# A change to a kernel

A Trainium2 kernel in raw Bass. Each change is traced through the code before it is run; then its result is given, and at the end why.

## The inputs

From the reference program:

~~~python
kernel_name = 'mk_vit_tower_d1_tok_img1024_r4_b172aa'
~~~

The reference program's inputs, by name, type and shape:

~~~text
x: float32 [8, 256, 256, 1]
L0_tok_Wa: float32 [1024, 1]
L0_tok_ba: float32 [1]
L0_tok_Wd1: float32 [3072, 3]
L0_tok_bd1: float32 [3]
L0_tok_Wd2: float32 [12288, 3]
L0_tok_bd2: float32 [3]
L0_tok_Wd3: float32 [49152, 3]
L0_tok_bd3: float32 [3]
L0_attn_A: float32 [64]
L0_attn_Wb: float32 [256, 64]
L0_attn_bb: float32 [64]
L0_attn_Wc: float32 [64, 256]
L0_attn_bc: float32 [256]
L0_attn_Wd: float32 [256, 256]
L0_attn_bd: float32 [256]
L0_attn_Wdelta: float32 [256, 64]
L0_attn_bdelta: float32 [64]
L0_ffn_clip_x: float32 [1]
L0_ffn_clip_down: float32 [1]
L0_ffn_w_gate: float32 [704, 256]
L0_ffn_w_up: float32 [704, 256]
L0_ffn_w_down: float32 [256, 704]
~~~

## The kernel

This version passes the check below. Parts that the changes do not touch are left out, as marked.

~~~python
from contextlib import ExitStack
import concourse.bass as bass
from concourse import mybir
def build_tower(nc, x, dot_weights, mixer_weights, channel_params, row_params, gate_rows, up_rows, down_rows, out):
    fp32, bf16, i16 = mybir.dt.float32, mybir.dt.bfloat16, mybir.dt.int16
    ALU, ACT, AX = mybir.AluOpType, mybir.ActivationFunctionType, mybir.AxisListType
    ABSMAX = bass.bass_isa.ReduceOp.absmax
    P = 128
    IMAGES, T, C, _ = x.shape
    HALVES = 2
    B = IMAGES // HALVES
    S = P // B
    R = T // S
    CH = C // P
    HID = P // 2
    INTER = down_rows.shape[2] - HID
    NT = INTER // P
    REST = INTER - NT * P
    TILES = NT + 1
    BLK = 512
    NBLK = HALVES * P * R // BLK
    TPB = BLK // P
    PAIR = B // 2 * T
    QMAX = 127.0
    EPS = 1e-5
    NW = 10
    A_, V_, H_, D_ = range(4)
    REF_ORDER = (H_, V_, D_)
    with ExitStack() as ctx:
        def sb(name, shape, dt=fp32):
            return ctx.enter_context(nc.sbuf_tensor(name, shape, dt))
        def sem(name):
            return ctx.enter_context(nc.semaphore(name))
        class Arena:
            def __init__(self, name, floats):
                self.tensor, self.floats, self.at = sb(name, [P, floats]), floats, 0
            def take(self, shape, dt=fp32, size=4):
# ... lines 38 to 47 left out
                sizes = dict(zip(names, shape[1:]))
                return v.rearrange(f"p ({' '.join(names)}) -> p {' '.join(names)}", **sizes) if len(names) > 1 else v
            def clear(self):
                self.at = 0
# ... lines 52 to 54 left out
        state_mem = Arena("state_mem", (7 * HALVES + 4 + 2 * HALVES) * PAIR)
# ... lines 56 to 136 left out
        diag = sb("diag", [P, CH, P])
        dn_row = sb("dn_row", [P, C])
        out_row = sb("out_row", [P, C])
        sig = sb("sig", [P, 3, 2])
        xmax = sb("xmax", [P, 3])
# ... lines 142 to 148 left out
        xq = state_mem.take([P, HALVES, R, C], bf16, 2)
        xqT = state_mem.take([P, NBLK, CH, BLK], bf16, 2)
        NU = NBLK * NT + NBLK // 2
        SIL, UPS = 5, 2
        silu = state_mem.take([P, SIL, BLK])
        early.clear()
        act = early.take([P, NU, BLK])
        amax = sb("amax", [P, NU // 2])
        amaxg = sb("amaxg", [P, NU // 2])
        amax1 = sb("amax1", [P, 1])
        ascale = sb("ascale", [P, 1])
        ainv = sb("ainv", [P, 1])
        raw.clear()
        act_i = raw.take([P, NU, BLK], i16, 2)
        up_s = raw.take([P, UPS, BLK])
        middle.clear()
        act_q = middle.take([P, NU, BLK], bf16, 2)
        WARM = (14, 20, 31, 6)
        NPAIR = HALVES * R // 2
        state_mem.clear()
        scaled = state_mem.take([P, 4, 2 * C])
        early.clear()
        res = early.take([P, NPAIR, 2 * C])
        bank = [ctx.enter_context(nc.psum_tensor(f"bank{n}", [P, 512], fp32)) for n in range(8)]
        OWN = [4, 0]
        def own(half, k):
            return bank[OWN[half] + k]
        def xq_bank(k, c):
            n = 6 + c if k == 0 else 6 + (k + 1) % 2
            at = 0 if k == 0 else c * BLK
            return bank[n][:, :].bitcast(bf16)[:, at:at + BLK]
        def down_bank(n, i):
            return bank[0 if (n, i) == (NPAIR - 1, 1) else n]
        x_in = [sem(f"x_in{n}") for n in range(3)]
        wT_in = sem("wT_in")
# ... lines 184 to 187 left out
        dve_seq, act_seq = sem("dve_seq"), sem("act_seq")
# ... lines 189 to 209 left out
        xqT_dve_ready, up_out, pool_act_ready = sem("xqT_dve_ready"), sem("up_out"), sem("pool_act_ready")
        acti_ready, actq_ready = sem("acti_ready"), sem("actq_ready")
        down_done, scaled_ready, res_ready = sem("down_done"), sem("scaled_ready"), sem("res_ready")
        dve_res_ready, stored = sem("dve_res_ready"), sem("stored")
        class Steps:
            def __init__(self, engine, semaphore):
                self.engine, self.semaphore, self.n = engine, semaphore, 0
            def mark(self, instruction):
                self.n += 1
                instruction.then_inc(self.semaphore, 1)
                return self.n
            def wait(self, n):
                self.engine.wait_ge(self.semaphore, n)
            def link(self, instruction):
                self.wait(self.mark(instruction))
        units = []
        for k in range(NBLK):
            units += [(t, k, None) for t in range(NT)]
            if k % 2:
                units.append((NT, k - 1, k))
        unit_of = {}
        for u, (t, k0, k1) in enumerate(units):
            unit_of[t, k0] = u
            if k1 is not None:
                unit_of[t, k1] = u
        UNITS_BY_BLOCK = [sum(1 for _, k0, k1 in units if max(k0, k1 or 0) <= k) for k in range(NBLK)]
        QUANT_ORDER, BLOCK_DONE = [], {}
        for k in range(NBLK):
            if k % 2 == 0:
                QUANT_ORDER.append(unit_of[NT, k])
            QUANT_ORDER += [unit_of[t, k] for t in range(NT)]
            BLOCK_DONE[k] = len(QUANT_ORDER)
        ROUND_ON_DVE = QUANT_ORDER[0:6:2] + QUANT_ORDER[6::3]
        POOL_PAIRS = (0, 1, 2, 3, 4)
        POOL_UNITS = (1, 3, 5, 7, 9, 11, 13, 15, 17, 19)
        def pool_units(n):
            return sum(1 for u in range(n) if u in POOL_UNITS)
        def dve_units(n):
            return n - pool_units(n)
        block = ctx.enter_context(nc.Block())
        @block.sync
        def _(sp_eng):
# ... lines 252 to 263 left out
            on_dve = 0
            for n in range(NPAIR):
                for cut in ((slice(0, 2 * C),) if n < NPAIR - 1 else (slice(0, C), slice(C, 2 * C))):
                    if n in POOL_PAIRS:
                        sp_eng.wait_ge(res_ready, POOL_PAIRS.index(n) + 1)
                    else:
                        on_dve += 1
                        sp_eng.wait_ge(dve_res_ready, on_dve)
                    sp_eng.dma_start(ov[n // (R // 2)][n % (R // 2)][:, cut], res[:, n, cut]).then_inc(stored, 16)
            sp_eng.wait_ge(stored, 16 * (NPAIR + 1))
        @block.gpsimd
        def _(pool):
            seq = Steps(pool, pool_seq)
            seq.mark(nc.gpsimd.memset(ident[:, :], 0.0))
            seq.link(nc.gpsimd.memset(ones[:, :], 1.0))
            nc.gpsimd.affine_select(out=ident[:, :], in_=ident[:, :], compare_op=ALU.not_equal, fill=1.0, base=0,
# ... lines 280 to 285 left out
            seq.link(nc.gpsimd.memset(strip_mask[:, :, :], 0.0))
            for level, (lo, hi) in enumerate(((0, 3), (3, 6), (6, NW))):
                for b in range(B):
                    step = seq.mark(nc.gpsimd.affine_select(
                        out=strip_mask[:, lo:hi, :], in_=strip_mask[:, lo:hi, :], compare_op=ALU.not_equal,
                        fill=0.5 ** (level + 1), base=-S * b, pattern=[[0, hi - lo], [-1, S]], channel_multiplier=1))
                    seq.wait(step)
            seq.mark(nc.gpsimd.memset(minus_half[:, :], -0.5))
            for k, scale in enumerate((0.25, 0.0625, 0.015625, 0.015625)):
                seq.mark(nc.gpsimd.memset(level_scale[:, k:k + 1], scale))
            seq.mark(nc.gpsimd.memset(ones3[:, :], 1.0))
            seq.link(nc.gpsimd.memset(restart[:, :], 1.0))
            seq.link(nc.gpsimd.memset(restart[:, 0:PAIR:T], 0.0))
# ... lines 299 to 312 left out
            for k in range(3):
                seq.link(nc.gpsimd.tensor_scalar(bsel[:, k, :], bpart[:, k, :], row_of3[:, k:k + 1], None, ALU.mult))
            seq.link(nc.gpsimd.tensor_tensor(bsel[:, 0, :], bsel[:, 0, :], bsel[:, 1, :], ALU.add))
            nc.gpsimd.tensor_tensor(bias3[:, :], bsel[:, 0, :], bsel[:, 2, :], ALU.add).then_inc(bias3_ready, 1)
            def inverse_std(n):
                norm, half = divmod(n, HALVES)
                pool.wait_ge(var_ready, n + 1)
                nc.gpsimd.tensor_tensor(rstd[:, norm, half, :], var[:, norm, half, :], minus_half[:, :],
                                        ALU.pow).then_inc(rstd_ready, 1)
# ... lines 322 to 324 left out
            nc.gpsimd.partition_all_reduce(gmax[:, :], xmax[:, :], P, ABSMAX).then_inc(gmax_ready, 1)
            for m, u in enumerate(POOL_UNITS):
                pool.wait_ge(silu_ready, u + 1)
                pool.wait_ge(up_out, m + 1)
                nc.gpsimd.tensor_tensor(act[:, u, :], up_s[:, m % UPS, :], silu[:, u % SIL, :],
                                        ALU.mult).then_inc(pool_act_ready, 1)
            pool.wait_ge(amax_ready, NU // 2)
            nc.gpsimd.partition_all_reduce(amaxg[:, :], amax[:, :], P, ABSMAX).then_inc(amaxg_ready, 1)
            for n in POOL_PAIRS:
# ... lines 334 to 339 left out
        def _(pe):
            def transpose(dst, src, eye):
                return nc.tensor.transpose(dst, src, eye)
            def keep_warm(count, into):
                for _ in range(count):
                    nc.tensor.matmul(into[:, :], ident16[:, :], restart[:, 0:PAIR // 2].bitcast(bf16), start=True, stop=True)
            def bands_transposed(half):
                pieces = [band[0][:, half, b, r * P:(r + 1) * P] for b in REF_ORDER for r in range(4)]
                pieces += [band[1][:, half, b, :] for b in REF_ORDER]
                pieces += [band[2][:, half, :, :].rearrange("p b n -> p (b n)")]
                for n, piece in enumerate(pieces):
                    if n == 0:
                        pe.wait_ge(bands[half], 1)
# ... lines 353 to 359 left out
            def dots(half):
                lg = own(half, 0)
                pe.wait_ge(wT_in, 16)
                for b in range(3):
                    pe.wait_ge(bT_ready[half], b + 1)
                    for r in range(4):
                        nc.tensor.matmul(lg[:, 0:3 * S], bandT[:, half, 4 * b + r, :],
                                         wT1[:, b, :, r::4], start=(b + r == 0), stop=(b == 2 and r == 3))
                pe.wait_ge(bT_ready[half], 4)
                for b in range(3):
# ... lines 370 to 373 left out
            def logits(half):
                if half == 0:
                    pe.wait_ge(rows_sem, 16)
                    pe.wait_ge(consts, 1)
                pe.wait_ge(part_ready, half + 1)
                lz = own(half, 0)[:, NW * S:NW * S + NW]
                nc.tensor.matmul(lz, same_image[:, :], part[:, half, :], start=True, stop=False)
                nc.tensor.matmul(lz, ones[0:1, :], bias10, start=False, stop=True).then_inc(logits_done, 1)
            def ffn_weights_transposed():
                for n in range(36):
# ... lines 384 to 390 left out
                    if kind < 2:
                        src = (wg_q, wu_q)[kind][:, t, c * P:(c + 1) * P]
                    else:
                        src = wdn_q[:, c, t * P:(t + 1) * P]
                    dst = own(0, n // 8 % 4)[:, :].bitcast(bf16)[:, (n % 8) * P:(n % 8 + 1) * P]
# ... lines 396 to 404 left out
            def xn_transposed(half, g):
                for c in range(CH):
                    for i in range(4):
                        r = 4 * g + i
                        if half == 1 and r >= R - 2:
                            pe.wait_ge(xn_late_ready, r - R + 3)
                        else:
                            pe.wait_ge(xn_ready, half * R + r + 1)
                        last = transpose(own(half, 2 * g + c)[:, i * P:(i + 1) * P],
                                         xn[:, half, r, c * P:(c + 1) * P], ident[:, :])
                    last.then_inc(xnT_psum, 1)
            def projections(half):
                if half == 0:
                    pe.wait_ge(mixer_in, 16)
                pe.wait_ge(xnT_ready, 4 * half + 4)
                for k, w in enumerate((wdel_t, wb_t)):
                    for pair in range(2):
                        for c in range(CH):
                            last = nc.tensor.matmul(own(half, k)[pair * HID:(pair + 1) * HID, :], w[:, c, :],
                                                    xnT[:, half, c, pair * PAIR:(pair + 1) * PAIR],
                                                    start=(c == 0), stop=(c == CH - 1))
                    last.then_inc(proj_done, 1)
            MIX = [2, 3, 0, 1]
            def mix_direct(half, banks):
                for n in banks:
                    if n == 2:
                        pe.wait_ge(relu_ready, half + 1)
                    if n == 3:
                        pe.wait_ge(bbar_ready, half + 1)
                    for i in range(2):
                        for c in range(CH):
                            nc.tensor.matmul(own(half, MIX[n])[:, i * C:(i + 1) * C], xnT[:, half, c, 2 * n + i::R],
                                             wd_t[:, c, :], start=(i == 0 and c == 0), stop=False,
                                             skip_group_check=True)
            def mix_state(half, banks):
# ... lines 440 to 451 left out
            def xq_transposed(k):
# ... lines 453 to 459 left out
                for c in range(CH):
                    dst = xq_bank(k, c)
                    for i in range(TPB):
                        half, r = divmod(k * TPB + i, R)
                        last = transpose(dst[:, i * P:(i + 1) * P],
                                         xq[:, half, r, c * P:(c + 1) * P], ident16[:, :])
                    if c == CH - 1 or k == 0:
                        last.then_inc(xqT_psum, 1)
            def gate_up(u):
# ... lines 469 to 474 left out
                for kind, done in ((0, gate_done), (1, up_done)):
                    if u >= 3:
                        if kind == 0:
                            pe.wait_ge(silu_ready, u - 2)
                        elif u - 3 in POOL_UNITS:
                            pe.wait_ge(up_out, pool_units(u - 2))
                        else:
                            pe.wait_ge(act_ready, dve_units(u - 2))
                    dst = bank[2 * (u % 3) + kind]
                    for n, k in enumerate((k0,) if k1 is None else (k0, k1)):
                        for c in range(CH):
                            w = wqT[:, 12 * kind + 2 * t + c, :]
                            if k1 is None:
                                last = nc.tensor.matmul(dst[:, :], w, xqT[:, k, c, :], start=(c == 0), stop=(c == CH - 1))
                            else:
                                last = nc.tensor.matmul(dst[n * REST:(n + 1) * REST, :], w[:, 0:REST],
                                                        xqT[:, k, c, :], start=(c == 0), stop=(c == CH - 1))
                    last.then_inc(done, 1)
            wdT = wqT[:, 24:36, :].rearrange("p (t c) n -> p t (c n)", c=CH)
            def down_tile(n, i, t, start, stop):
                k = 2 * n // TPB
                q = (2 * n + i) % TPB
                rows = slice(0, P) if t < NT else slice((k % 2) * REST, (k % 2 + 1) * REST)
                return nc.tensor.matmul(down_bank(n, i)[:, i * C:(i + 1) * C],
                                        act_q[rows, unit_of[t, k], q * P:(q + 1) * P], wdT[rows, t, :],
                                        start=start, stop=stop, skip_group_check=True)
            def down_first_block():
                for m, t in enumerate((NT, *range(NT))):
                    pe.wait_ge(actq_ready, m + 1)
                    for n in range(TPB // 2):
                        for i in range(2):
                            last = down_tile(n, i, t, start=(m == 0 and i == 0), stop=(m == NT))
                        if m == NT:
                            last.then_inc(down_done, 1)
            def down(n):
                pe.wait_ge(actq_ready, BLOCK_DONE[2 * n // TPB])
                for i in range(2):
                    if (n, i) == (NPAIR - 1, 1):
                        pe.wait_ge(scaled_ready, 1)
                    for t in range(TILES):
                        last = down_tile(n, i, t, start=(t == 0), stop=(t == NT))
                    if i == 1 or n == NPAIR - 1:
                        last.then_inc(down_done, 1)
            pe.wait_ge(ident_ready, 1)
            pe.wait_ge(x_in[0], 16)
# ... lines 520 to 545 left out
            xq_transposed(0)
            for k in range(NBLK):
                first = UNITS_BY_BLOCK[k - 1] if k else 0
                for u in range(first, UNITS_BY_BLOCK[k]):
                    if u == first + 2 and k + 1 < NBLK:
                        xq_transposed(k + 1)
                    gate_up(u)
            keep_warm(WARM[2], bank[7])
            down_first_block()
            for n in range(TPB // 2, NPAIR):
                down(n)
        @block.scalar
        def _(sc):
            seq = Steps(sc, act_seq)
            def coefficients():
                sc.wait_ge(col_in, 16)
                seq.mark(nc.scalar.activation(acol[:, 3:4], cols[:, 0:1], ACT.Relu))
                seq.link(nc.scalar.activation(acol[:, 0:1], cols[:, 0:1], ACT.Abs))
                seq.link(nc.scalar.activation(acol[:, 1:2], acol[:, 0:1], ACT.Exp, scale=-1.0))
                nc.scalar.activation(sig[:, 0, :], cols[:, 3:5], ACT.Exp, scale=-1.0).then_inc(clip_e, 1)
                nc.scalar.activation(acol[:, 2:3], acol[:, 1:2], ACT.Ln, bias=1.0).then_inc(acol_a, 1)
            def bands_out(half, groups):
                for g in groups:
                    sc.wait_ge(bT_psum[half], g + 1)
                    nc.scalar.activation(bandT[:, half, 4 * g:4 * g + 4, :].rearrange("p n q -> p (n q)"),
                                         own(half, g)[:, :], ACT.Copy).then_inc(bT_ready[half], 1)
            def softmax_exp(half):
                sc.wait_ge(z_ready, half + 1)
                nc.scalar.activation(ez[:, half, :], zc[:, half, :], ACT.Exp).then_inc(ez_ready, 1)
            def scale_vertical(half):
                sc.wait_ge(wts_ready, half + 1)
                for n in (2, 1, 0):
                    nc.scalar.activation(vband[n][:, half, :], band[n][:, half, V_, :], ACT.Copy,
                                         scale=wts[:, half, 3 * n + 1:3 * n + 2]).then_inc(v_ready, 1)
            def quantise_weights(kind):
                if kind == 0:
                    sc.wait_ge(winv_ready, 1)
                if kind < 2:
                    for t in range(TILES):
                        last = nc.scalar.activation((wg_i, wu_i)[kind][:, t, :], (wg_f, wu_f)[kind][:, t, :], ACT.Copy,
                                                    scale=winv[:, kind, t:t + 1])
                else:
                    for c in range(CH):
                        last = nc.scalar.activation(wdn_i[:, c, :], wdn_f[:, c, :], ACT.Copy, scale=winv[:, 2, c:c + 1])
                last.then_inc(wi_ready, 1)
            def ffn_weights_out(groups):
                for g in groups:
                    n = min(8, 36 - 8 * g)
                    sc.wait_ge(wqT_psum, g + 1)
                    nc.scalar.activation(wqT[:, 8 * g:8 * g + n, :].rearrange("p n q -> p (n q)"),
                                         own(0, g % 4)[:, :].bitcast(bf16)[:, 0:n * P], ACT.Copy).then_inc(wqT_ready, 1)
                if 4 in groups:
                    sc.wait_ge(dn_psum, 1)
                    nc.scalar.activation(dn_row[:, :], own(0, 1)[:, 0:C], ACT.Copy).then_inc(wqT_ready, 1)
            def normalise(norm, half, rows):
                sc.wait_ge(nmr_ready, norm * HALVES + half + 1)
                for r in rows:
                    nc.scalar.activation(xn[:, half, r, :], h[:, half, r, :], ACT.Identity,
                                         bias=nmr[:, norm, half, r:r + 1],
                                         scale=rstd[:, norm, half, r:r + 1]).then_inc(xn_ready, 1)
            def xn_out(half):
                for g in range(2):
                    for c in range(CH):
                        k = 2 * g + c
                        sc.wait_ge(xnT_psum, 4 * half + k + 1)
                        dst = xnT[:, half, c, :].rearrange("p (q r) -> p r q", r=R)[:, 4 * g:4 * g + 4, :]
                        nc.scalar.activation(dst, own(half, k)[:, :].rearrange("p (r q) -> p r q", r=4),
                                             ACT.Copy).then_inc(xnT_ready, 1)
            def softplus(half):
                sc.wait_ge(proj_done, 2 * half + 1)
                step = seq.mark(nc.scalar.activation(za[:, half, :], own(half, 0)[:, :], ACT.Abs, bias=cols[:, 2:3]))
                nc.scalar.activation(relu[:, half, :], own(half, 0)[:, :], ACT.Relu, bias=cols[:, 2:3]).then_inc(relu_ready, 1)
                seq.wait(step)
                seq.link(nc.scalar.activation(za[:, half, :], za[:, half, :], ACT.Exp, scale=-1.0))
                nc.scalar.activation(sp[:, half, :], za[:, half, :], ACT.Ln, bias=1.0).then_inc(sp_ready, 1)
            def decay_rate(half):
                sc.wait_ge(delta_ready, half + 1)
                if half == 0:
                    sc.wait_ge(acol_ready, 1)
                nc.scalar.activation(rate[:, :], delta[:, :], ACT.Copy, scale=acol[:, 4:5]).then_inc(rate_ready, 1)
            def decays(half):
                sc.wait_ge(alog_ready, half + 1)
                v = lambda t: t[:, half, :].rearrange("p (a t) -> p a t", t=T)
                nc.scalar.activation(v(edn)[:, :, 1:T], v(alog)[:, :, 0:T - 1], ACT.Exp, scale=-1.0).then_inc(edn_ready, 1)
                nc.scalar.activation(eup[:, half, :], alog[:, half, :], ACT.Exp).then_inc(eup_ready, 1)
# ... lines 631 to 658 left out
            def xq_out(k):
                sc.wait_ge(xqT_psum, k + 2)
                nc.scalar.activation(xqT[:, k, :, :].rearrange("p c t -> p (c t)"),
                                     bank[6 + (k + 1) % 2][:, :].bitcast(bf16), ACT.Copy).then_inc(xqT_ready, 1)
            sc.wait_ge(xinv_ready, 1)
            nc.scalar.activation(xq_i[:, 0, TPB:R, :], xn[:, 0, TPB:R, :], ACT.Copy, scale=xinv[:, :]).then_inc(xqi_ready, 1)
            sc.wait_ge(xqT_psum, 1)
            nc.scalar.activation(xqT[:, 0, 0, :], xq_bank(0, 0), ACT.Copy).then_inc(xqT_ready, 1)
            sc.wait_ge(gscale_ready, 1)
            for u, (t, k0, k1) in enumerate(units):
                if u - 2 in UNITS_BY_BLOCK[0:2]:
                    xq_out(2 + UNITS_BY_BLOCK.index(u - 2))
                sc.wait_ge(gate_done, u + 1)
                if u >= SIL:
                    if u - SIL in POOL_UNITS:
                        sc.wait_ge(pool_act_ready, pool_units(u - SIL + 1))
                    else:
                        sc.wait_ge(act_ready, dve_units(u - SIL + 1))
                nc.scalar.activation(silu[:, u % SIL, :], bank[2 * (u % 3)][:, :], ACT.Silu,
# ... lines 678 to 685 left out
            sc.wait_ge(ainv_ready, 1)
            for u in QUANT_ORDER:
                if u not in ROUND_ON_DVE:
                    nc.scalar.activation(act_i[:, u, :], act[:, u, :], ACT.Copy, scale=ainv[:, :]).then_inc(acti_ready, 1)
        @block.vector
        def _(dve):
            seq = Steps(dve, dve_seq)
            tt, ts, stt = nc.vector.tensor_tensor, nc.vector.tensor_scalar, nc.vector.scalar_tensor_tensor
            def analyse_level(n, half):
                rows, width = R >> n, C >> (n + 1)
                lh = lohi[n]
                if n == 0:
                    src = xt[:, half, :, :]
                    for q in range(2 if half == 0 else 1):
                        dve.wait_ge(x_in[q if half == 0 else 2], 16)
                        rr = slice(q * R // 2, (q + 1) * R // 2) if half == 0 else slice(0, R)
                        tt(lh[:, 0, rr, :], src[:, rr, 0::2], src[:, rr, 1::2], ALU.add)
                        step = seq.mark(tt(lh[:, 1, rr, :], src[:, rr, 0::2], src[:, rr, 1::2], ALU.subtract))
                else:
                    src = band[n - 1][:, half, A_, :].rearrange("p (r c) -> p r c", r=rows)
                    tt(lh[:, 0, :, :], src[:, :, 0::2], src[:, :, 1::2], ALU.add)
                    step = seq.mark(tt(lh[:, 1, :, :], src[:, :, 0::2], src[:, :, 1::2], ALU.subtract))
                seq.wait(step)
                dst = band[n][:, half, :, :].rearrange("p b (r c) -> p b r c", c=width)
                for op, lo in ((ALU.subtract, H_), (ALU.add, A_)):
# ... lines 711 to 714 left out
            def own_strips(half):
                if half == 0:
                    dve.wait_ge(consts, 1)
                    nc.vector.tensor_copy(ident16[:, :], ident[:, :])
                dve.wait_ge(dots_done, half + 1)
                seq.link(tt(picked[:, half, :, :].rearrange("p j s -> p (j s)"), own(half, 0)[:, 0:NW * S],
                            strip_mask[:, :, :].rearrange("p j s -> p (j s)"), ALU.mult))
                nc.vector.tensor_reduce(part[:, half, :], picked[:, half, :, :], AX.X, ALU.add).then_inc(part_ready, 1)
            def shifted_logits(half):
                dve.wait_ge(logits_done, half + 1)
                lz = own(half, 0)[:, NW * S:NW * S + NW]
                l9 = lz[:, 0:9].rearrange("p (l j) -> p l j", j=3)
                seq.mark(ts(zc[:, half, 9:10], lz[:, 9:10], -1.0, None, ALU.mult))
                seq.link(nc.vector.tensor_reduce(top[:, half, :], l9, AX.X, ALU.max))
                tt(zc[:, half, 0:9].rearrange("p (l j) -> p l j", j=3), l9,
                   top[:, half, :].unsqueeze(2).to_broadcast([P, 3, 3]), ALU.subtract).then_inc(z_ready, 1)
            def band_weights(half):
                dve.wait_ge(ez_ready, half + 1)
                e9 = ez[:, half, 0:9].rearrange("p (l j) -> p l j", j=3)
                seq.mark(ts(den[:, half, 3:4], ez[:, half, 9:10], 1.0, None, ALU.add))
                seq.link(nc.vector.tensor_reduce(den[:, half, 0:3], e9, AX.X, ALU.add))
                seq.link(nc.vector.reciprocal(rden[:, half, :], den[:, half, :]))
                seq.link(tt(rscl[:, half, :], rden[:, half, :], level_scale[:, :], ALU.mult))
                tt(wts[:, half, :].rearrange("p (l j) -> p l j", j=3), e9,
                   rscl[:, half, 0:3].unsqueeze(2).to_broadcast([P, 3, 3]), ALU.mult).then_inc(wts_ready, 1)
                dve.wait_ge(wts_ready, half + 1)
                seq.mark(ts(avg3[:, half, :], band[2][:, half, A_, :], rscl[:, half, 3:4], None, ALU.mult))
                seq.link(ts(wneg[:, half, :], wts[:, half, :], -1.0, None, ALU.mult))
            def synthesise_level(n, half):
                width = C >> (n + 1)
                bandv = band[n][:, half, :, :].rearrange("p b (r c) -> p b r c", c=width)
                avg = rec[n + 1] if n < 2 else avg3[:, half, :].unsqueeze(1)
                dst = syn[n]
                vert = vband[n][:, half, :].rearrange("p (r c) -> p r c", c=width)
                for odd, w in enumerate((wts, wneg)):
                    stt(dst[:, 0, odd::2, :], bandv[:, H_, :, :], w[:, half, 3 * n:3 * n + 1], avg, ALU.mult, ALU.add)
                dve.wait_ge(v_ready, 3 * half + 3 - n)
                for odd, w in enumerate((wts, wneg)):
                    step = seq.mark(stt(dst[:, 1, odd::2, :], bandv[:, D_, :, :], w[:, half, 3 * n + 2:3 * n + 3], vert,
                                        ALU.mult, ALU.add))
                seq.wait(step)
                full = rec[n] if n else h[:, half, :, :]
                tt(full[:, :, 0::2], dst[:, 0, :, :], dst[:, 1, :, :], ALU.add)
                seq.link(tt(full[:, :, 1::2], dst[:, 0, :, :], dst[:, 1, :, :], ALU.subtract))
            def moments(norm, half, n):
                return seq.mark(nc.vector.bn_stats(stats[:, norm, half, 2 * n:2 * n + 2, :].rearrange("p r k -> p (r k)"),
                                                   h[:, half, 2 * n:2 * n + 2, :].rearrange("p r c -> p c r")))
            def variances(norm, half, step):
                seq.wait(step)
                ts(var[:, norm, half, :], stats[:, norm, half, :, 2], 1.0 / C, EPS, ALU.mult, ALU.add).then_inc(var_ready, 1)
            def centre(norm, half):
                dve.wait_ge(rstd_ready, norm * HALVES + half + 1)
                stt(nmr[:, norm, half, :], stats[:, norm, half, :, 1], -1.0, rstd[:, norm, half, :],
                    ALU.mult, ALU.mult).then_inc(nmr_ready, 1)
            def normalise_rows(norm, rows):
                dve.wait_ge(nmr_ready, norm * HALVES + 2)
                for r in rows:
                    ts(xn[:, 1, r, :], h[:, 1, r, :], rstd[:, norm, 1, r:r + 1], nmr[:, norm, 1, r:r + 1], ALU.mult,
                       ALU.add).then_inc(xn_late_ready, 1)
            def small_coefficients():
                dve.wait_ge(acol_a, 1)
                seq.link(tt(acol[:, 4:5], acol[:, 2:3], acol[:, 3:4], ALU.add))
                ts(acol[:, 4:5], acol[:, 4:5], -1.0, None, ALU.mult).then_inc(acol_ready, 1)
                dve.wait_ge(clip_e, 1)
                seq.link(ts(sig[:, 1, :], sig[:, 0, :], 1.0, None, ALU.add))
                seq.link(nc.vector.reciprocal(sig[:, 2, :], sig[:, 1, :]))
                seq.link(ts(sig[:, 2, :], sig[:, 2, :], 1.0 / QMAX, None, ALU.mult))
            def weight_maxima(kind):
                if kind < 2:
                    dve.wait_ge((gate_in, up_in)[kind], 16)
                    src = (wg_f, wu_f)[kind][:, :, :]
                    dst = wabs[:, kind, :]
                else:
                    dve.wait_ge(down_in, 16)
                    src, dst = wdn_f[:, :, 0:INTER], wabs[:, 2, 0:CH]
                return seq.mark(nc.vector.tensor_reduce(dst, src, AX.X, ALU.max, apply_absolute_value=True))
            def weight_scales(step):
                seq.wait(step)
                for kind, n in ((0, TILES), (1, TILES), (2, CH)):
                    step = seq.mark(ts(wscale[:, kind, 0:n], wabs[:, kind, 0:n], 1.0 / QMAX, None, ALU.mult))
                seq.wait(step)
                for kind, n in ((0, TILES), (1, TILES), (2, CH)):
                    last = nc.vector.reciprocal(winv[:, kind, 0:n], wscale[:, kind, 0:n])
                last.then_inc(winv_ready, 1)
                for c in range(CH):
                    last = ts(diag[:, c, :], ident[:, :], wscale[:, 2, c:c + 1], None, ALU.mult)
                last.then_inc(diag_ready, 1)
            def clamp_weights(kind):
                dve.wait_ge(wi_ready, kind + 1)
                src, dst = ((wg_i, wg_q), (wu_i, wu_q), (wdn_i, wdn_q))[kind]
                ts(dst[:, :, :], src[:, :, :], QMAX, -QMAX - 1.0, ALU.min, ALU.max).then_inc(wq_ready, 1)
            def state_inputs(half):
                dve.wait_ge(sp_ready, half + 1)
                dve.wait_ge(relu_ready, half + 1)
                tt(delta[:, :], relu[:, half, :], sp[:, half, :], ALU.add).then_inc(delta_ready, 1)
                dve.wait_ge(delta_ready, half + 1)
                dve.wait_ge(proj_done, 2 * half + 2)
                stt(bbar[:, half, :], own(half, 1)[:, :], cols[:, 1:2], delta[:, :],
                    ALU.add, ALU.mult).then_inc(bbar_ready, 1)
                dve.wait_ge(rate_ready, half + 1)
                seq.link(nc.vector.tensor_tensor_scan(csum[:, :], restart[:, :], rate[:, :], 0.0,
                                                      ALU.mult, ALU.add))
                ts(alog[:, half, :], csum[:, :], -20.0, 20.0, ALU.max, ALU.min).then_inc(alog_ready, 1)
            def state(half):
                dve.wait_ge(edn_ready, half + 1)
                dve.wait_ge(bbar_ready, half + 1)
                seq.link(tt(bsh[:, :], bbar[:, half, :], edn[:, half, :], ALU.mult))
                seq.link(nc.vector.tensor_tensor_scan(hs[:, :], restart[:, :], bsh[:, :], 0.0,
                                                      ALU.mult, ALU.add))
                dve.wait_ge(eup_ready, half + 1)
                tt(hT[:, half, :], eup[:, half, :], hs[:, :], ALU.mult).then_inc(hT_ready, 1)
            def add_mix(half, pairs):
                for n in pairs:
                    dve.wait_ge(mix_done, half * R // 2 + n + 1)
                    rows = h[:, half, 2 * n:2 * n + 2, :].rearrange("p r c -> p (r c)")
                    tt(rows, own(half, (2, 3, 0, 1)[n])[:, :], rows, ALU.add).then_inc(mix_added, 1)
                    dve.wait_ge(mix_added, half * R // 2 + n + 1)
                    step = moments(1, half, n)
                return step
            def maximum(half, k, rows):
                return nc.vector.tensor_reduce(xmax[:, k:k + 1], xn[:, half, rows, :].rearrange("p r c -> p (r c)"), AX.X,
                                               ALU.max, apply_absolute_value=True)
            for n in range(3):
                analyse_level(n, 0)
            analyse_level(0, 1)
            own_strips(0)
            for n in (1, 2):
                analyse_level(n, 1)
            shifted_logits(0)
            band_weights(0)
            synthesise_level(2, 0)
            synthesise_level(1, 0)
            own_strips(1)
            synthesise_level(0, 0)
            shifted_logits(1)
            for n in range(R // 2):
                step = moments(0, 0, n)
            variances(0, 0, step)
            band_weights(1)
            synthesise_level(2, 1)
            synthesise_level(1, 1)
            centre(0, 0)
            synthesise_level(0, 1)
            for n in range(R // 2):
                step = moments(0, 1, n)
            variances(0, 1, step)
            small_coefficients()
            step = weight_maxima(0)
            centre(0, 1)
            normalise_rows(0, range(R - 2, R))
            state_inputs(0)
            weight_maxima(1)
            state(0)
            weight_scales(weight_maxima(2))
            state_inputs(1)
            clamp_weights(0)
            add_mix(0, (0, 1))
            state(1)
            step = add_mix(0, (2, 3))
            variances(1, 0, step)
            clamp_weights(1)
            clamp_weights(2)
            add_mix(1, (0, 1))
            centre(1, 0)
            step = add_mix(1, (2, 3))
            variances(1, 1, step)
            dve.wait_ge(xn_ready, (HALVES + 1) * R - 2)
            maximum(0, 0, slice(0, R)).then_inc(xmax_ready, 1)
            centre(1, 1)
            normalise_rows(1, range(R // 2, R))
            dve.wait_ge(xn_late_ready, 2 + R // 2)
            maximum(1, 1, slice(R // 2, R)).then_inc(xmax_ready, 1)
            dve.wait_ge(xn_ready, (HALVES + 1) * R - 2 + R // 2)
            maximum(1, 2, slice(0, R // 2)).then_inc(xmax_ready, 1)
            dve.wait_ge(gmax_ready, 1)
            seq.link(tt(gmax1[:, :], gmax[:, 0:1], gmax[:, 1:2], ALU.max))
            seq.link(stt(xscale[:, :], gmax1[:, :], gmax[:, 2:3], sig[:, 2, 0:1], ALU.max, ALU.mult))
            nc.vector.reciprocal(xinv[:, :], xscale[:, :]).then_inc(xinv_ready, 1)
            dve.wait_ge(xinv_ready, 1)
            def quantise_input(k):
                half, g = divmod(k, R // TPB)
                rows = slice(g * TPB, (g + 1) * TPB)
                if k == 1:
                    dve.wait_ge(xqi_ready, 1)
                else:
                    seq.link(ts(xq_i[:, half, rows, :], xn[:, half, rows, :], xinv[:, 0:1], None, ALU.mult))
                ts(xq[:, half, rows, :], xq_i[:, half, rows, :], QMAX, -QMAX - 1.0, ALU.min, ALU.max).then_inc(xq_ready, 1)
            quantise_input(0)
            ts(gscale[:, :, :], wscale[:, 0:2, :], xscale[:, 0:1], None, ALU.mult).then_inc(gscale_ready, 1)
            quantise_input(1)
            dve.wait_ge(xqT_psum, 2)
            nc.vector.tensor_copy(xqT[:, 0, 1, :], xq_bank(0, 1)).then_inc(xqT_dve_ready, 1)
            dve.wait_ge(gscale_ready, 1)
            quantise_input(2)
            def pair_maximum(m):
                dve.wait_ge(act_ready, dve_units(2 * m + 2))
                if pool_units(2 * m + 2):
                    dve.wait_ge(pool_act_ready, pool_units(2 * m + 2))
                nc.vector.tensor_reduce(amax[:, m:m + 1], act[:, 2 * m:2 * m + 2, :].rearrange("p a t -> p (a t)"),
                                        AX.X, ALU.max, apply_absolute_value=True).then_inc(amax_ready, 1)
            for u, (t, k0, k1) in enumerate(units):
                if u not in POOL_UNITS:
                    dve.wait_ge(silu_ready, u + 1)
                    dve.wait_ge(up_done, u + 1)
                    stt(act[:, u, :], bank[2 * (u % 3) + 1][:, :], gscale[:, 1, t:t + 1], silu[:, u % SIL, :],
                        ALU.mult, ALU.mult).then_inc(act_ready, 1)
                if u == 0:
                    quantise_input(3)
                    dve.wait_ge(xqT_psum, 3)
                    nc.vector.tensor_copy(xqT[:, 1, :, :].rearrange("p c t -> p (c t)"),
                                          bank[6][:, :].bitcast(bf16)).then_inc(xqT_dve_ready, 1)
                if u % 2 == 0 and u >= 4:
                    pair_maximum(u // 2 - 2)
            for m in (NU // 2 - 2, NU // 2 - 1):
                pair_maximum(m)
            dve.wait_ge(amaxg_ready, 1)
            seq.link(nc.vector.tensor_reduce(amax1[:, :], amaxg[:, :], AX.X, ALU.max))
            seq.link(tt(ascale[:, :], amax1[:, :], sig[:, 2, 1:2], ALU.mult))
            nc.vector.reciprocal(ainv[:, :], ascale[:, :]).then_inc(ainv_ready, 1)
            dve.wait_ge(ainv_ready, 1)
            def clamp(u):
                ts(act_q[:, u, :], act_i[:, u, :], QMAX, -QMAX - 1.0, ALU.min, ALU.max).then_inc(actq_ready, 1)
            rounded, on_act, clamped = {}, 0, 0
            for m, u in enumerate(QUANT_ORDER + [None]):
                if u in ROUND_ON_DVE:
                    rounded[u] = seq.mark(ts(act_i[:, u, :], act[:, u, :], ainv[:, 0:1], None, ALU.mult))
                if m:
                    v = QUANT_ORDER[m - 1]
                    if v in rounded:
                        seq.wait(rounded[v])
                    else:
                        on_act += 1
                        dve.wait_ge(acti_ready, on_act)
                    clamp(v)
            seq.link(ts(out_row[:, :], dn_row[:, :], ascale[:, 0:1], None, ALU.mult))
            def residual(n, first, tiles):
                half, g = divmod(n, R // 2)
                cut = slice(first * C, (first + tiles) * C)
                rows = h[:, half, 2 * g:2 * g + 2, :].rearrange("p r c -> p (r c)")[:, cut]
                step = tt(scaled[:, n % 4, cut].rearrange("p (i c) -> p i c", i=tiles),
                          down_bank(n, first)[:, cut].rearrange("p (i c) -> p i c", i=tiles),
                          out_row[:, :].unsqueeze(1).to_broadcast([P, tiles, C]), ALU.mult)
                if n in POOL_PAIRS:
                    step.then_inc(scaled_ready, 1)
                else:
                    seq.link(step)
                    step = tt(res[:, n, cut], scaled[:, n % 4, cut], rows, ALU.add)
                    step.then_inc(dve_res_ready, 1)
            for n in range(NPAIR):
                dve.wait_ge(down_done, n + 1)
                if n >= 4 and n - 4 in POOL_PAIRS:
                    dve.wait_ge(res_ready, POOL_PAIRS.index(n - 4) + 1)
                if n < NPAIR - 1:
                    residual(n, 0, 2)
            residual(NPAIR - 1, 0, 1)
            dve.wait_ge(down_done, NPAIR + 1)
            residual(NPAIR - 1, 1, 1)
def laid_out(i):
    import numpy as np
    P, C, HID = 128, 256, 64
    w3, w2, w1 = (np.asarray(i[f"L0_tok_Wd{k}"]) for k in (3, 2, 1))
    level1 = w3.reshape(3, P, P, 3).transpose(2, 0, 3, 1).reshape(P, -1)
    level2 = w2.reshape(3, 32, P, 3).transpose(2, 0, 3, 1).reshape(P, -1)
    level3 = np.zeros((4, 32, 4, 32), np.float32)
    level3[0, :, 3, :] = np.asarray(i["L0_tok_Wa"]).reshape(32, 32).T
    for k, band in enumerate((2, 1, 3)):
        level3[band, :, 0:3, :] = w1.reshape(3, 32, 32, 3)[k].transpose(1, 2, 0)
    dot_weights = np.concatenate([level1, level2, level3.reshape(P, -1)], 1)
    def by_channel(w):
        return np.asarray(w).reshape(2, P, -1).transpose(1, 0, 2).reshape(P, -1)
    mixer_weights = np.concatenate([by_channel(i["L0_attn_Wdelta"]), by_channel(i["L0_attn_Wb"]),
                                    by_channel(i["L0_attn_Wd"]), np.tile(np.asarray(i["L0_attn_Wc"]), (2, 1))], 1)
    per_channel = [np.tile(np.asarray(i[n]), P // len(i[n]))
                   for n in ("L0_attn_A", "L0_attn_bb", "L0_attn_bdelta", "L0_ffn_clip_x", "L0_ffn_clip_down")]
    rows = [np.asarray(i[n]) for n in ("L0_attn_bc", "L0_attn_bd", "L0_tok_bd3", "L0_tok_bd2", "L0_tok_bd1", "L0_tok_ba")]
    def by_tile(w):
        w = np.asarray(w)
        return np.concatenate([w, w[-HID:]]).reshape(-1, P, C).transpose(1, 0, 2)
    down = np.asarray(i["L0_ffn_w_down"])
    down = np.concatenate([down, down[:, -HID:]], 1).reshape(2, P, -1).transpose(1, 0, 2)
    return {"x": np.asarray(i["x"]), "dot_weights": dot_weights, "mixer_weights": mixer_weights,
            "channel_params": np.stack(per_channel, 1), "row_params": np.tile(np.concatenate(rows), (3, 1)),
            "gate_rows": by_tile(i["L0_ffn_w_gate"]), "up_rows": by_tile(i["L0_ffn_w_up"]), "down_rows": down}
def kernel(**inputs):
    import numpy as np
    import concourse.bacc as bacc
    from concourse.bass_utils import run_bass_kernel_spmd
    nc = bacc.Bacc("TRN2", target_bir_lowering=False, num_devices=1)
    arrays, args = {}, []
    for name, a in laid_out(inputs).items():
        a = np.ascontiguousarray(a)
        arrays[f"in_{name}"] = a
        args.append(nc.dram_tensor(f"in_{name}", a.shape, mybir.dt.from_np(a.dtype), kind="ExternalInput").ap())
    shape = inputs["x"].shape[:3]
    args.append(nc.dram_tensor("out", shape, mybir.dt.float32, kind="ExternalOutput").ap())
    build_tower(nc, *args)
    return run_bass_kernel_spmd(nc, [arrays], core_ids=[0]).results[0]["out"]
~~~

## The check

Each version is built for the chip and then run in the instruction-level simulator with its race detector on. The run must end, and the outputs must be finite and agree with the reference within bounds. A version can fail by a data race, a semaphore race, a deadlock, NaN or inf, wrong values, a read of memory that it has not written, or a refusal by the build. The simulator fills memory that was never written with NaN and refuses most reads of bytes that still belong to an earlier tile. The race detector takes semaphore waits and drains, with what follows from them, as order. Queue order serves between TensorE's matmuls and transposes, except in the row-tile case below; on another engine it does not order a compute instruction's write after an earlier compute instruction's read, whatever the distance. It also counts as data races, when nothing orders them, two engines on one PSUM bank and 32-partition quadrant, reads included; two matmuls from different row tiles of one tiling mode into one bank and quadrant; and two Pool instructions in which different Q7 cores both read or both write the same 16 partitions, the cores being counted from each operand's start partition. A wait on an engine's compute instruction covers its earlier compute instructions. Most reads of SBUF or PSUM bytes last written under another tensor's name are refused, padding included.

## Change 1, to the kernel above

~~~diff
--- before.py
+++ after.py
@@ -923,10 +923,9 @@
                     dve.wait_ge(xqT_psum, 3)
                     nc.vector.tensor_copy(xqT[:, 1, :, :].rearrange("p c t -> p (c t)"),
                                           bank[6][:, :].bitcast(bf16)).then_inc(xqT_dve_ready, 1)
-                if u % 2 == 0 and u >= 4:
-                    pair_maximum(u // 2 - 2)
-            for m in (NU // 2 - 2, NU // 2 - 1):
-                pair_maximum(m)
+                if u % 2 and u >= 3:
+                    pair_maximum(u // 2 - 1)
+            pair_maximum(NU // 2 - 1)
             dve.wait_ge(amaxg_ready, 1)
             seq.link(nc.vector.tensor_reduce(amax1[:, :], amaxg[:, :], AX.X, ALU.max))
             seq.link(tt(ascale[:, :], amax1[:, :], sig[:, 2, 1:2], ALU.mult))
@@ -934,19 +933,6 @@
             dve.wait_ge(ainv_ready, 1)
             def clamp(u):
                 ts(act_q[:, u, :], act_i[:, u, :], QMAX, -QMAX - 1.0, ALU.min, ALU.max).then_inc(actq_ready, 1)
-            rounded, on_act, clamped = {}, 0, 0
-            for m, u in enumerate(QUANT_ORDER + [None]):
-                if u in ROUND_ON_DVE:
-                    rounded[u] = seq.mark(ts(act_i[:, u, :], act[:, u, :], ainv[:, 0:1], None, ALU.mult))
-                if m:
-                    v = QUANT_ORDER[m - 1]
-                    if v in rounded:
-                        seq.wait(rounded[v])
-                    else:
-                        on_act += 1
-                        dve.wait_ge(acti_ready, on_act)
-                    clamp(v)
-            seq.link(ts(out_row[:, :], dn_row[:, :], ascale[:, 0:1], None, ALU.mult))
             def residual(n, first, tiles):
                 half, g = divmod(n, R // 2)
                 cut = slice(first * C, (first + tiles) * C)
@@ -960,12 +946,34 @@
                     seq.link(step)
                     step = tt(res[:, n, cut], scaled[:, n % 4, cut], rows, ALU.add)
                     step.then_inc(dve_res_ready, 1)
-            for n in range(NPAIR):
-                dve.wait_ge(down_done, n + 1)
+            def slot_free(n):
                 if n >= 4 and n - 4 in POOL_PAIRS:
                     dve.wait_ge(res_ready, POOL_PAIRS.index(n - 4) + 1)
-                if n < NPAIR - 1:
-                    residual(n, 0, 2)
+            def scaled_pair(n):
+                dve.wait_ge(down_done, n + 1)
+                slot_free(n)
+                residual(n, 0, 2)
+            rounded, on_act = {}, 0
+            for m, u in enumerate(QUANT_ORDER + [None]):
+                if u in ROUND_ON_DVE:
+                    rounded[u] = seq.mark(ts(act_i[:, u, :], act[:, u, :], ainv[:, 0:1], None, ALU.mult))
+                if m:
+                    v = QUANT_ORDER[m - 1]
+                    if v in rounded:
+                        seq.wait(rounded[v])
+                    else:
+                        on_act += 1
+                        dve.wait_ge(acti_ready, on_act)
+                    clamp(v)
+                    if m == BLOCK_DONE[0]:
+                        seq.link(ts(out_row[:, :], dn_row[:, :], ascale[:, 0:1], None, ALU.mult))
+                    for n in range(TPB // 2):
+                        if m == BLOCK_DONE[NBLK - 2] + 2 * n:
+                            scaled_pair(n)
+            for n in range(TPB // 2, NPAIR - 1):
+                scaled_pair(n)
+            dve.wait_ge(down_done, NPAIR)
+            slot_free(NPAIR - 1)
             residual(NPAIR - 1, 0, 1)
             dve.wait_ge(down_done, NPAIR + 1)
             residual(NPAIR - 1, 1, 1)
~~~

### Trace

1. The diff, hunk by hunk.
 - Hunk 1: the issue point of `pair_maximum(m)` moves from after even unit `u = 2m+4` to odd `u = 2m+3`, with one call after the loop. Touches `act`, `amax`, `act_ready`, `pool_act_ready`, `amax_ready`.
 - Hunk 2: removes the round-and-clamp loop and the `out_row` product from before `residual`. Touches `act_i`, `act_q`, `acti_ready`, `actq_ready`, `dve_seq`, `out_row`.
 - Hunk 3: adds `slot_free` and `scaled_pair`, puts the loop after them, computes `out_row` at `m == BLOCK_DONE[0]`, and issues pairs 0 and 1 inside the loop. Touches banks 0 and 1, `scaled`, `res` (by Pool), `down_done`, `scaled_ready`, `res_ready`.

2. Constants. C = 256 and CH = 2; `xn_out` uses two groups of four rows, so R = 8; the projections fill a bank, so PAIR = 512. NBLK = 2·128·8/512 = 4, TPB = 4, NPAIR = 8. `wqT[:, 24:36]` gives TILES = 6, hence NT = 5 and NU = 22. Units: block 0 has 0–4, block 1 has 5–9 plus 10, block 2 has 11–15, block 3 has 16–20 plus 21. `QUANT_ORDER` = 10,0,1,2,3,4 | 5–9 | 21,11–15 | 16–20, with `BLOCK_DONE` = 6, 11, 17, 22.

3. Maxima count. `u // 2 - 1` gives m=0 at u=3, m=4 at u=11, m=9 at u=21; the trailing call gives m=10. Eleven increments meet `pool.wait_ge(amax_ready, NU // 2)` = 11, each column written once.

4. Are the maxima ordered after their inputs? For m=0 the waits are `act_ready >= dve_units(2)` = 1 and `pool_act_ready >= 1`, covering units 0 and 1. For m=9: 10 and 10, units 18 and 19. For m=10: 12 and 10, units 20 and 21; unit 21 belongs to DVE and is issued before. The waits are inside `pair_maximum` and travelled with it.

5. Can the earlier wait form a cycle? At u=2m+3 DVE has issued units through 2m+2 and waits for Pool unit 2m+1 before issuing 2m+4. Pool needs `silu_ready` 2m+2 and `up_out` m+1. The ACT lines raising `up_out` are left out, but PE's up matmul of unit 2m+4 waits for it, and gate 2m+5 follows on the PE queue. So in a version that ends, ACT must issue it before its wait on gate 2m+5. Reaching ACT iteration 2m+4 needs the up matmul of gate_up(2m+3), which waits only for unit 2m, and ACT's silu slot needs unit 2m-1. Both precede DVE's stop. For m=9, even a copy after the last silu needs only unit 17 through gate_up(20) and unit 16 through the silu slot. The input transposes at PE units 7 and 13 rely on `quantise_input(2)` and `(3)`, issued by u=0. Part of gate_up and xq_transposed is left out; the printed waits show no cycle.

6. Removed block: its waits were `seq.wait(rounded[v])` and `acti_ready`; both reappear unchanged. `clamped` had no reader. The DVE-rounded units are 10,1,3,5,8,11,14,17,20, and the other thirteen increment `acti_ready`, matched by `on_act`. The extra `seq.link` at m=6 only raises the counter; stored step numbers stay valid as at-least thresholds.

7. `out_row` moved to m=6. Who orders `dn_row` before that read? ACT writes `dn_row` in `ffn_weights_out`, before its activation rounding. DVE waits `acti_ready >= 1` at m=2 for unit 0, and a wait on an ACT instruction covers its earlier ones. The product is linked, so the reads of `out_row` from m=17 on are ordered even on the same engine.

8. Trips. m=1: round unit 0? It is not on DVE; clamp unit 10. m=6: round 5, clamp 4, form `out_row`. m=17: `QUANT_ORDER[17]` = 16 is ACT's; clamp 15, then `scaled_pair(0)`. m=19: clamp 17, then `scaled_pair(1)`. m=22: u is None, clamp 20, then pairs 2–6 follow.

9. Deadlock at m=17? `down_done >= 1` needs `down_first_block`, whose last wait is `actq_ready` 6; 17 clamps are already issued. It increments `down_done` to 2, so m=19 is served too. PE then takes down(2), down(3) at 11, down(4), down(5) at 17, down(6), down(7) at 22. DVE needs nothing beyond 2 before clamp 22. The second half of down(7) needs `scaled_ready` 1, given by pair 0. No cycle.

10. PSUM. Pair 0 reads bank 0 after its final accumulation; PE may be in bank 1 or later. Pair 1 reads bank 1 after count 2. Down(2)–down(7) write banks 2–7; only (7,1) returns to bank 0, guarded by `pe.wait_ge(scaled_ready, 1)`. No shared bank at once.

11. The alias that matters: `res` restarts `early`, where `act` lies. Each `res[:, n]` is 512 floats, exactly `act` unit n. Pool can now write res 0 and 1 while rounding still runs. Is any of act 0–1 unread? Units 0–9 were all clamped by m=11; ACT's reads are covered by `acti_ready`, DVE's by `seq.wait(rounded[v])`, before the product whose `then_inc(scaled_ready, 1)` releases Pool. Remaining ACT reads are units 11 and above, from float 5632. Pool's exact wait is in left-out lines; they are unchanged and were needed already for reading `scaled`. The maxima's reads of `act` are covered by `amax_ready`.

12. `scaled` restarts `state_mem`: 2048 floats, within the old xq/state area ahead of silu. Its PE readers finished before `down_done`, the Pool and ACT users of `silu` before `ainv_ready`. Outstanding ACT rounding touches `act` and `act_i`, in other arenas. That disjointness holds at m=17.

13. Tail. Slots: `slot_free(4..7)` waits `res_ready` 1,2,3,4 before overwriting slots 0–3. `down_done` totals 2+5+2 = 9, matching waits 8 and 9. The sync engine's store counts and pair membership are unchanged, and `res` pairs 5–7 by DVE come after all clamps.

14. Weighing. Operands and dtypes are the earlier ones, so no build refusal arises. The riskiest new access is Pool's early write of res 0–1 over `act`, closed by `dve.wait_ge(acti_ready, on_act)` and `seq.wait(rounded[v])` before pair 0 at m=17. The second risk, the earlier maximum wait, closes on the three-unit PE lag. The forecast is that the version passes.

Verdict before the run: it passes the check (chance of passing: 92 in 100).

### Result

The version passed the check.

## Why change 1 passed

A near version failed with a data race:

~~~text
RaceCondition: Single-core race (core 0)
WRITE(state_mem) without proper synchronization with prior op READ(state_mem) which is Pool instruction #71, but this WRITE is only synchronized with Pool instructions through #70.
Prior Instruction I-234 :  PL TensorTensor wait:S[scaled_ready]>=4 out=[dt.float32@early_set+1536:[[14208, 128], [1, 512]]] in=[dt.float32@state_mem_set+1536:[[11264, 128], [1, 512]], dt.float32@h0_set+1536:[[4096, 128], [1, 512]]] op=AluOpType.add  update:S[res_ready]++1
[cut]
~~~

From that version to this one:

~~~diff
--- before.py
+++ after.py
@@ -947,8 +947,10 @@
                     step = tt(res[:, n, cut], scaled[:, n % 4, cut], rows, ALU.add)
                     step.then_inc(dve_res_ready, 1)
+            def slot_free(n):
+                if n >= 4 and n - 4 in POOL_PAIRS:
+                    dve.wait_ge(res_ready, POOL_PAIRS.index(n - 4) + 1)
             def scaled_pair(n):
                 dve.wait_ge(down_done, n + 1)
-                if n >= 4 and n - 4 in POOL_PAIRS:
-                    dve.wait_ge(res_ready, POOL_PAIRS.index(n - 4) + 1)
+                slot_free(n)
                 residual(n, 0, 2)
             rounded, on_act = {}, 0
@@ -972,4 +974,5 @@
                 scaled_pair(n)
             dve.wait_ge(down_done, NPAIR)
+            slot_free(NPAIR - 1)
             residual(NPAIR - 1, 0, 1)
             dve.wait_ge(down_done, NPAIR + 1)
~~~

The easiest thing to lose was the reuse of `scaled[:, n % 4, cut]` by the last pair. With `NPAIR` 8, pair 7 takes slot 3, which Pool reads for pair 3. The old loop ran `n` up to 7 and waited on `res_ready` before its `if n < NPAIR - 1`, so the wait also protected the split last pair. The new loop stops at `NPAIR - 1`, and `residual(NPAIR - 1, 0, 1)` stands outside it. `slot_free(NPAIR - 1)` restores `dve.wait_ge(res_ready, 4)`.

The near version lacks that call. Its last `res_ready` wait is pair 6's, for 3. The message matches: I-234 waits `S[scaled_ready]>=4` and reads `state_mem_set+1536`, which is 3 · 512, slot 3. It is Pool #71, while the write is ordered only through #70. The message names the read; the writer is likely the first half of pair 7.

`down_done` cannot stand in for that wait. PE's `pe.wait_ge(scaled_ready, 1)` follows DVE's first product, and says nothing of Pool's fourth addition.

The deciding rule, from the code and the message: a DVE write over bytes that Pool reads needs a wait reaching that Pool instruction. The engines are unsynchronized without semaphores, by the Trainium skill.

The trace in hindsight. The forecast was right. Step 13 decided it: it lists waits 1, 2, 3, 4 for `slot_free(4..7)` before slots 0–3 are overwritten, and the fourth is the one the near version lacks. Step 14 ranked Pool's early write of `res` over `act` first; the near run shows the slot wait was the exposed place. Steps 5 and 11 rested partly on left-out lines, the `up_out` increments and Pool's wait before its residual additions; the message shows the latter as `S[scaled_ready]>=4` for pair 3. The pass settles for the simulator the doubts over the earlier maxima and the early `res` writes; the chip was not run.

To carry over. When a loop over a rotating buffer is cut short and its last item is issued by hand, check that every wait the old loop made for that item, above all the slot-release wait on the other engine's read, is still made before its write.
